# A change to a kernel

A Trainium2 kernel in raw Bass. Each change is traced through the code before it is run; then its result is given, and at the end why.

## The inputs

From the reference program:

~~~python
kernel_name = 'mk_adj_preln_d4_adj_r2_33a170'
~~~

The reference program's inputs, by name, type and shape:

~~~text
x: float32 [16, 512, 256]
adj: bool [16, 512, 512]
L0_gnn_Wq: float32 [256, 256]
L0_gnn_Wk: float32 [256, 256]
L0_gnn_Wv: float32 [256, 256]
L0_gnn_Wo: float32 [256, 256]
L0_gnn_bo: float32 [256]
L1_gnn_gamma: float32 [256]
L1_gnn_beta: float32 [256]
L1_gnn_w_qkv: float32 [1536, 256]
L1_gnn_w_out: float32 [256, 512]
L1_gnn_b_out: float32 [256]
L2_gnn_W: float32 [4, 256, 256]
L2_gnn_bW: float32 [4, 256]
L2_gnn_attn: float32 [4, 256, 256]
L2_gnn_A_w: float32 [256, 1024]
L2_gnn_fc_w: float32 [256, 256]
L2_gnn_g1_w: float32 [256, 256]
L2_gnn_g2_w: float32 [256, 256]
L2_gnn_gbias: float32 [256]
L3_gnn_Wq: float32 [256, 256]
L3_gnn_Wk: float32 [256, 256]
L3_gnn_Wv: float32 [256, 256]
L3_gnn_Wo: float32 [256, 256]
L3_gnn_bo: float32 [256]
~~~

## The kernel

This version passes the check below. Parts that the changes do not touch are left out, as marked.

~~~python
from contextlib import ExitStack
import concourse.bass as bass
from concourse import mybir
ALU = mybir.AluOpType
ACT = mybir.ActivationFunctionType
F32 = mybir.dt.float32
F32R = mybir.dt.float32r
BF16 = mybir.dt.bfloat16
U8 = mybir.dt.uint8
P = 128
BATCHES = 16
ROWS = 512
DIM = 256
RT = ROWS // P
CT = DIM // P
HEAD = 64
GROUP = 4
PER_LOOP = 2
# ... lines 19 to 24 left out
HI, LO = 0, 1
# ... lines 26 to 32 left out
    def sem(name):
        given.append(nc.alloc_semaphore(name=f"{layer}_{name}"))
        return given[-1]
# ... lines 36 to 40 left out
def split_weights(nc, loads, sems):
    staged_in, hi_made, lo_made = sems
    def stage(sync):
        for n, (moves, _, _, _) in enumerate(loads):
            for to, source in moves:
                sync.dma_start(to, source).then_inc(staged_in[n], 16)
# ... lines 47 to 64 left out
def attention_layer(nc, layer, x_in, x_out, adj, w_qkv, w_out, b_out, heads, gamma=None, beta=None):
# ... lines 66 to 72 left out
    H_AHEAD = 4
# ... lines 74 to 77 left out
    def exists(j):
        return 0 <= j < PAIRS_ALL
# ... lines 80 to 85 left out
        at = {}
# ... lines 87 to 103 left out
    def through(*chunk):
        return NUMBER[chunk] + 1
# ... lines 106 to 109 left out
    RING, BANKS = 6, 3
    def bank_of(chunk):
        n = NUMBER[chunk]
        kind, _, part = chunk
        if n < len(BEFORE):
            return n % 4
        return KEY_BANK if kind in "kq" else VALUE_BANK if kind == "v" or part == 0 else LAST_BANK
# ... lines 117 to 123 left out
    with ExitStack() as ctx:
        def sb(name, shape, dt):
            return ctx.enter_context(nc.sbuf_tensor(f"{layer}_{name}", shape, dt))
        def psum(name, shape):
            return ctx.enter_context(nc.psum_tensor(f"{layer}_{name}", shape, F32))
        sem = layer_semaphores(nc, ctx, layer)
# ... lines 130 to 143 left out
        normed_x = sb("normed_x", [P, RT, DIM], F32)
        hT_full = sb("hT_full", [P, CT, ROWS], F32)
# ... lines 146 to 179 left out
        normed_done = sem("normed_done")
        res_ready = sem("res_ready")
        front_done = sem("front_done")
        front_hi = sem("front_hi")
        front_read = sem("front_read")
# ... lines 185 to 206 left out
        with nc.Block() as block:
# ... lines 208 to 219 left out
            def _(sync):
# ... lines 221 to 226 left out
                def store(n):
                    sync.wait_ge(front_read, through("y", n, 1))
# ... lines 229 to 232 left out
                sync.dma_start(bias_row[:], b_out.rearrange("(a c) -> a c", a=1).to_broadcast([P, DIM])).then_inc(consts_in, 16)
# ... lines 234 to 241 left out
                for n in range(BATCHES):
                    if n + 2 < BATCHES:
                        sync.wait_ge(normed_done, n + 1)
# ... lines 245 to 256 left out
            def _(pool):
# ... lines 258 to 273 left out
                def rows_transposed(n):
                    if n > 0:
                        pool.wait_ge(front_done, through("h", n - 1, 1))
# ... lines 277 to 283 left out
                def norm_last(n):
                    pool.wait_ge(mean_var_done, n + 1)
                    if own_norm:
                        nc.gpsimd.tensor_scalar(var_eps[:], mean_var[0][:, :, 1], EPS, EPS, ALU.add, ALU.mult).then_inc(eps_scaled, 1)
                        pool.wait_ge(eps_scaled, n + 1)
                        nc.gpsimd.tensor_tensor(var_eps[:], mean_var[1][:, :, 1], var_eps[:], ALU.add).then_inc(var_eps_done, 1)
                    else:
                        nc.gpsimd.tensor_scalar(var_eps[:], mean_var[0][:, :, 1], EPS, 1.0, ALU.add, ALU.mult).then_inc(var_eps_done, 1)
# ... lines 292 to 300 left out
                    step.then_inc(normed_done, 1)
# ... lines 302 to 306 left out
                def hT_rest(n):
                    for part in range(CT):
                        pool.wait_ge(front_read, through("h", n, part))
# ... lines 310 to 319 left out
                def output_sum(j):
# ... lines 321 to 323 left out
                    nc.gpsimd.tensor_tensor(oT_sum[:], oT_parts[HI][:], oT_parts[LO][:], ALU.add).then_inc(oT_summed, 1)
# ... lines 325 to 373 left out
            def _(act):
                def front(chunk):
                    kind, n, part = chunk
                    act.wait_ge(front_done, through(*chunk))
# ... lines 378 to 397 left out
                def output_hi(j):
                    if j > PAIRS:
                        act.wait_ge(front_done, through("y", (j - PAIRS - 1) // PAIRS, 1))
# ... lines 401 to 457 left out
            def _(dve):
                def front(chunk):
                    kind, n, part = chunk
                    if kind == "y":
                        dve.wait_ge(front_done, through(*chunk))
# ... lines 463 to 465 left out
                        step = nc.vector.tensor_tensor(at, bank(chunk).rearrange("p (t c) -> p t c", t=2), at, ALU.add)
                        step.then_inc(front_read, 1)
                        return
                    dve.wait_ge(front_hi, acted(chunk))
                    if kind == "h" and own_norm:
                        if n > 0:
                            dve.wait_ge(hT_ready, CT * n)
                        step = nc.vector.tensor_scalar(
                            hT_full[:, part], bank(chunk), affine[:, 0, part:part + 1], affine[:, 1, part:part + 1],
                            ALU.mult, ALU.add)
                    elif kind == "h":
                        step = nc.vector.scalar_tensor_tensor(
                            hT[LO][:, n % 2, part], bank(chunk), 0.0, exact(hT[HI][:, n % 2, part]), ALU.max, ALU.subtract)
                    elif kind == "k":
                        step = nc.vector.tensor_tensor(kT[LO][:, n % 2], bank(chunk), exact(kT[HI][:, n % 2]), ALU.subtract)
                    elif kind == "q":
# ... lines 482 to 486 left out
                    step.then_inc(front_read, 1)
# ... lines 488 to 496 left out
                def norm_first(n, step):
                    if step == 0:
                        dve.wait_ge(x_loaded[n % 2], n // 2 * 16 + 16)
                        if n > 0:
                            dve.wait_ge(normed_done, n)
# ... lines 502 to 505 left out
                def norm_again(n, step):
                    if step == 0:
                        dve.wait_ge(centred, n + 1)
                    if step < RT:
                        norm_stats(n, 1, normed_x, step)
                    else:
                        norm_means(n, 1, mean_var_done)
                def mask_scores(j, group, n):
# ... lines 514 to 518 left out
                    nc.vector.tensor_tensor_reduce(
                        probs[:, h % 4, q], scores_ps[:, 2 * m + a], mask[:, b % 2, q], -SCALE, LEAST,
                        ALU.add, ALU.min, row_shift[:, h % 4, q:q + 1],
# ... lines 522 to 532 left out
                def norm_steps(j, a, *steps):
                    first, again = batch_due(j, H_AHEAD + 1 + own_norm), batch_due(j, H_AHEAD + 1)
                    for step in steps:
                        if a == 0 and first is not None:
                            norm_first(first, step)
                        if a == 1 and own_norm and again is not None:
                            norm_again(again, step)
                def slot(h):
# ... lines 541 to 545 left out
                    if exists(j + 1):
# ... lines 547 to 549 left out
                    if exists(j + 1):
# ... lines 551 to 556 left out
                    if exists(j + 1):
# ... lines 558 to 600 left out
            def _(pe):
                def front_hT(chunk):
                    _, n, part = chunk
                    if part == 0:
                        pe.wait_ge(normed_done, n + 1)
                    for q in range(RT):
                        mm = nc.tensor.transpose(bank(chunk)[:, q * P:(q + 1) * P], normed_x[:, q, part * P:(part + 1) * P], ident[:])
                    return mm
                def front_qk(chunk):
                    kind, j, _ = chunk
                    n = j // PAIRS
                    if kind == "k" and j % PAIRS == 0:
                        if own_norm:
                            pe.wait_ge(hT_ready, CT * (n + 1))
                        else:
                            pe.wait_ge(front_read, through("h", n, 1))
                    at = j % PAIRS * P
                    for m, (i, l) in enumerate(PASSES):
                        for t in range(CT):
                            mm = nc.tensor.matmul(bank(chunk), wqkv[i][:, t, 1 if kind == "k" else 0, at:at + P], hT[l][:, n % 2, t],
                                                  start=(m + t == 0), stop=(m == 2 and t == CT - 1))
                    return mm
                def front_v(chunk):
                    _, g, part = chunk
                    n, at = 2 * g // PAIRS, 2 * g % PAIRS * P
                    for m in range(2):
                        q = 2 * part + m
                        for l, (i, j) in enumerate(PASSES):
                            for t in range(CT):
                                mm = nc.tensor.matmul(
                                    bank(chunk)[:, m * DIM:(m + 1) * DIM], hT[i][:, n % 2, t, q * P:(q + 1) * P],
                                    wqkv[j][:, t, 2, at:at + GROUP * HEAD],
                                    start=(l + t == 0), stop=(l == 2 and t == CT - 1))
                    return mm
                def front_y(chunk):
# ... lines 636 to 638 left out
                    for m in range(2):
                        q = 2 * part + m
                        for l, (i, j) in enumerate(PASSES):
                            for p in range(PAIRS):
                                mm = nc.tensor.matmul(
                                    bank(chunk)[:, m * DIM:(m + 1) * DIM],
                                    oT[i][:, (n * PAIRS + p) % (PAIRS + 1), q * P:(q + 1) * P], wout[j][:, p],
                                    start=(l + p == 0), stop=(l == 2 and p == PAIRS - 1))
                    return mm
                FRONTS = {"h": front_hT, "k": front_qk, "q": front_qk, "v": front_v, "y": front_y}
                def front(chunk, j=-1, a=0):
                    if bank_of(chunk) in MASKED_AT:
                        last = 4 * (2 * min(j + 1, PAIRS_ALL - 1) + (a if exists(j + 1) else 1))
                        pe.wait_ge(masked, last + MASKED_AT[bank_of(chunk)])
                    if bank_before(chunk):
                        pe.wait_ge(front_read, bank_before(chunk))
                    FRONTS[chunk[0]](chunk).then_inc(front_done, 1)
                def scores(j, group):
                    read = through("q", j, 0)
                    first = 4 * (2 * j + group)
                    for m in range(2):
                        if first > 0:
                            pe.wait_ge(masked, first - 1 + m)
                        for number in ((KEY_BANK,), (VALUE_BANK, LAST_BANK))[m]:
                            read = max(read, bank_read(number, j - 1, group))
                        pe.wait_ge(front_read, read)
                        q = 2 * group + m
                        for n, (i, l) in enumerate(PASSES):
                            for a in range(2):
                                own = slice(a * HEAD, (a + 1) * HEAD)
                                mm = nc.tensor.matmul(
                                    scores_ps[:, 2 * m + a], qT[i][own, j % 2, q * P:(q + 1) * P], kT[l][own, j % 2],
                                    start=(n == 0), stop=(n == 2))
                                if n == 2:
                                    mm.then_inc(scores_done, 1)
                def transpose(h, t):
                    if not is_head(h):
                        return
                    if t == 0:
                        pe.wait_ge(probs_ready, 4 * h + 4 + 2 * (1 - h % 2))
                        if h == 0:
                            pe.wait_ge(front_read, len(BEFORE))
# ... lines 681 to 683 left out
                    for q in range(RT):
                        mm = nc.tensor.transpose(pT_ps[:, i % BANKS, q * P:(q + 1) * P],
                                                 probs[:, h % 4, q, t * P:(t + 1) * P], ident[:])
                    mm.then_inc(pT_done, 1)
                def times_values(h, t):
                    if not is_head(h):
                        return
                    if t == 0:
                        if h % GROUP == 0:
                            pe.wait_ge(front_read, through("v", h // GROUP, 1))
# ... lines 694 to 696 left out
                    for i in (HI, LO):
                        mm = nc.tensor.matmul(oT_ps[:], v_sb[:, h // GROUP % 2, t, h % GROUP], pT[i][:, (RT * h + t) % RING],
                                              start=(t == 0 and i == HI), stop=(t == RT - 1 and i == LO))
                    if t == RT - 1:
                        mm.then_inc(oT_done, 1)
                def slot(h):
# ... lines 703 to 707 left out
                    if exists(j + 1):
# ... lines 709 to 736 left out
def gated_layer(nc, layer, x_in, x_out, adj_t, w_rows, w_cols, attn_t, b_heads, mix, small, gate_bias):
    HEADS = w_rows.shape[1]
    GR = DIM + 1
# ... lines 740 to 743 left out
    with ExitStack() as ctx:
        sem = layer_semaphores(nc, ctx, layer)
        def sb(name, shape, dt, to=ctx):
            return to.enter_context(nc.sbuf_tensor(f"{layer}_{name}", shape, dt))
        w_sb = [sb(f"w{i}", [P, CT, HEADS * DIM], F32R) for i in (HI, LO)]
        gw_sb = [sb(f"gw{i}", [P, CT, HEADS, DIM], F32R) for i in (HI, LO)]
# ... lines 750 to 756 stand in the diff
        ident = sb("ident", [P, P], F32)
        minus_half = sb("minus_half", [P, RT], F32)
        x_sb = sb("x_sb", [P, PER_LOOP, RT, DIM], F32)
        res = sb("res", [P, PER_LOOP, RT, DIM], F32)
        adj_sb = sb("adj_sb", [P, PER_LOOP, RT, ROWS], U8)
        stats = sb("stats", [P, RT, 6], F32)
        mean_var = sb("mean_var", [P, RT, 2], F32)
        var_eps = sb("var_eps", [P, RT], F32)
        rstd = sb("rstd", [P, RT], F32)
        normed_x = sb("normed_x", [P, RT, DIM], F32)
        x_loaded = [sem(f"x_loaded{i}") for i in range(PER_LOOP)]
        adj_loaded = [sem(f"adj_loaded{i}") for i in range(PER_LOOP)]
        res_loaded = [sem(f"res_loaded{i}") for i in range(PER_LOOP)]
        stats_done = sem("stats_done")
        mean_var_done = sem("mean_var_done")
# ... lines 772 to 777 stand in the diff
        adj_src = adj_t.rearrange(rows, p=P)
        with ExitStack() as pre:
            w_stage = sb("w_stage", [P, CT * HEADS * DIM], F32, pre)
            mix_stage = sb("mix_stage", [P, HEADS * CT * DIM], F32, pre)
            small_stage = sb("small_stage", [P, 3 * CT * DIM], F32, pre)
            wb = sb("wb", [P, CT, HEADS, GR], F32, pre)
            attn_sb = sb("attn_sb", [P, CT, HEADS, DIM], F32, pre)
            aw = sb("aw", [P, CT, HEADS, GR], F32, pre)
# ... lines 786 to 788 left out
            banks = pre.enter_context(nc.psum_tensor(f"{layer}_banks", [P, 2 * HEADS, ROWS], F32))
# ... lines 790 to 794 left out
            rest_hi = sem("rest_hi")
            rest_lo = sem("rest_lo")
            ident_made = sem("ident_made")
            ones_made = sem("ones_made")
            aw_done = sem("aw_done")
            aw_kept = sem("aw_kept")
            gw_done = sem("gw_done")
# ... lines 802 to 807 stand in the diff
                ([(w_stage[:].rearrange("p (t n) -> p t n", t=CT), w_cols.rearrange("(t p) n -> p t n", p=P))],
                 w_stage[:], *(w[:].rearrange("p t n -> p (t n)") for w in w_sb)),
            ], (staged_in[0:1], weights_hi, weights_lo))
            stage_rest, make_rest_hi, make_rest_lo = split_weights(nc, [
                ([(mix_stage[:].rearrange("p (t n) -> p t n", t=HEADS * CT), mix.rearrange("(t p) n -> p t n", p=P))],
                 mix_stage[:], *(w[:].rearrange("p t n -> p (t n)") for w in mix_sb)),
# ... lines 814 to 817 left out
            with nc.Block() as block:
                @block.sync
                def _(sync):
                    with nc.allow_non_contiguous_dma(reason="columns of biases"):
                        sync.dma_start(attn_sb[:], attn_t.rearrange("(t p) h o -> p t h o", p=P)).then_inc(rows_in, 16)
                        for t in range(CT):
                            sync.dma_start(wb[:, t, :, 0:DIM], w_rows[t * P:(t + 1) * P]).then_inc(rows_in, 16)
                            sync.dma_start(wb[:, t, :, DIM], b_heads[:, t * P:(t + 1) * P].rearrange("h p -> p h")).then_inc(rows_in, 16)
                        sync.dma_start(x_sb[:, 0], x_src[0]).then_inc(x_loaded[0], 16)
                        stage_w(sync)
                        sync.dma_start(wh_bias[:], b_heads.rearrange("h o -> (h o)").rearrange("(a n) -> a n", a=1).to_broadcast([P, HEADS * DIM])).then_inc(biases_in, 16)
# ... lines 829 to 838 left out
                def _(pool):
# ... lines 840 to 842 left out
                    nc.gpsimd.tensor_scalar(var_eps[:], mean_var[:, :, 1], EPS, 1.0, ALU.add, ALU.mult).then_inc(var_eps_done, 1)
# ... lines 844 to 847 left out
                def _(pe):
                    pe.wait_ge(rows_in, 80)
                    for h in range(HEADS):
                        for o in range(CT):
                            for t in range(CT):
                                mm = nc.tensor.matmul(banks[:, h * CT + o, 0:GR], attn_sb[:, t, h, o * P:(o + 1) * P],
                                                      wb[:, t, h], start=(t == 0), stop=(t == CT - 1))
                            mm.then_inc(aw_done, 1)
                    for h in range(HEADS):
# ... lines 857 to 866 stand in the diff
                                nc.tensor.matmul(banks[:, 0, i * HEADS + h:i * HEADS + h + 1], wb[:, t, h, i * P:(i + 1) * P],
                                                 aw[:, t, h, DIM:GR], start=(t == 0), stop=(t == CT - 1))
                    pe.wait_ge(b_attn_b_made, 1)
                    pe.wait_ge(ones_made, 1)
                    for t in range(CT):
                        mm = nc.tensor.matmul(banks[:, 1, 0:HEADS], ones[:], b_attn_b[:, t], start=(t == 0), stop=(t == CT - 1))
                    mm.then_inc(vectors_done, 1)
                @block.scalar
                def _(act):
                    make_w_hi(act)
                    for h in range(HEADS):
                        for i in range(CT):
                            act.wait_ge(gw_done, h * CT + i + 1)
                            nc.scalar.activation(gw_sb[HI][:, i, h], banks[:, h * CT + i, 0:DIM], ACT.Copy).then_inc(gw_hi, 1)
# ... lines 881 to 884 left out
                def _(dve):
# ... lines 886 to 893 left out
                    for h in range(HEADS):
                        for o in range(CT):
                            dve.wait_ge(aw_done, h * CT + o + 1)
                            nc.vector.tensor_copy(aw[:, o, h], banks[:, h * CT + o, 0:GR]).then_inc(aw_kept, 1)
                    dve.wait_ge(rstd_done, 1)
                    for q in range(RT):
                        step = nc.vector.tensor_scalar(normed_x[:, q], x_sb[:, 0, q], mean_var[:, q, 0:1],
                                                       rstd[:, q:q + 1], ALU.subtract, ALU.mult)
                    step.then_inc(normed_done, 1)
                    make_w_lo(dve)
                    dve.wait_ge(rows_in, 80)
                    dve.wait_ge(aw_kept, HEADS * CT)
                    nc.vector.tensor_tensor(b_attn_b[:], wb[:, :, :, DIM], aw[:, :, :, DIM], ALU.mult).then_inc(b_attn_b_made, 1)
                    for h in range(HEADS):
# ... lines 908 to 921 stand in the diff
        wh_full = sb("wh_full", [P, RT, DIM], F32)
        wh = [sb(f"wh{i}", [P, 2, RT, DIM], F32R) for i in (HI, LO)]
        a_full = sb("a_full", [P, RT, ROWS], F32)
        a_sb = [sb(f"a{i}", [P, RT, ROWS], F32R) for i in (HI, LO)]
        hpT = [sb(f"hpT{i}", [P, CT, ROWS], F32R) for i in (HI, LO)]
        ha_full = sb("ha_full", [P, CT, ROWS], F32)
        ha = [sb(f"ha{i}", [P, CT, ROWS], F32R) for i in (HI, LO)]
        hf_full = sb("hf_full", [P, CT, ROWS], F32)
        hf = [sb(f"hf{i}", [P, CT, ROWS], F32R) for i in (HI, LO)]
        gate = sb("gate", [P, CT, ROWS], F32)
        def psum(name, shape):
            return ctx.enter_context(nc.psum_tensor(f"{layer}_{name}", shape, F32))
        scores_ps = psum("scores_ps", [P, 2, ROWS])
        front_ps = psum("front_ps", [P, 2, ROWS])
        hp_ps = psum("hp_ps", [P, CT, ROWS])
        ha_ps = psum("ha_ps", [P, CT, ROWS])
        stored = [sem(f"stored{i}") for i in range(PER_LOOP)]
        passed = sem("passed")
        front_done = sem("front_done")
        front_read = sem("front_read")
# ... lines 942 to 953 left out
        hp_done = sem("hp_done")
        hp_hi = sem("hp_hi")
        hp_lo = sem("hp_lo")
        ha_done = sem("ha_done")
        ha_hi = sem("ha_hi")
        ha_lo = sem("ha_lo")
# ... lines 960 to 966 stand in the diff
                if s == 0:
                    at[1] += [("gate", 0, b - 1)]
                    at[2] += [("gate", 1, b - 1)]
# ... lines 970 to 976 stand in the diff
                elif s == 3:
                    at[2] += [("hf", 1, b)]
            def there(chunk):
                kind, _, to = chunk
                return 0 <= to < (HEADS_ALL if kind in "gw" else BATCHES)
            return [[c for c in point if there(c)] for point in at]
        LAST = HEADS_ALL + HEADS
        chunks = [(n, c) for n in range(-1, LAST) for point in side_work(n) for c in point]
        def before(kinds, n, c):
            at = chunks.index((n, c))
            return sum(x[0] in kinds for _, x in chunks[:at])
# ... lines 988 to 994 stand in the diff
        def times(it, each, value):
            return it * each + value
        def exists(n):
            return n < HEADS_ALL
        def parity(n):
            return n // HEADS % PER_LOOP
# ... lines 1001 to 1008 left out
        with nc.Block() as block:
            @block.sync
            def _(sync):
# ... lines 1012 to 1014 left out
                with sync.Fori(0, LOOPS - 1) as it:
                    for b in range(PER_LOOP):
                        own_wait(sync, normed_done, times(it, PER_LOOP, b + 1), passed)
# ... lines 1018 to 1029 left out
            def _(pool):
                def rstd_step(it, b):
                    own_wait(pool, mean_var_done, times(it, PER_LOOP, b + 1), passed)
                    nc.gpsimd.tensor_scalar(var_eps[:], mean_var[:, :, 1], EPS, 1.0, ALU.add, ALU.mult).then_inc(var_eps_done, 1)
                    pool.wait_ge(var_eps_done, times(it, PER_LOOP, b + 1))
                    nc.gpsimd.tensor_tensor(rstd[:], var_eps[:], minus_half[:], ALU.pow).then_inc(rstd_done, 1)
                def side(it, n, c):
                    kind, part, to = c
                    acted = times(it, per_loop(BY_ACT), before(BY_ACT, n, c) + 1)
                    if kind == "w":
                        pool.wait_ge(front_act, acted)
                        at = slice(2 * part, 2 * part + 2)
                        nc.gpsimd.tensor_tensor(wh[LO][:, to % 2, at], wh_full[:, at], exact(wh[HI][:, to % 2, at]),
                                                ALU.subtract).then_inc(wh_ready, 1)
                    elif kind == "gate":
                        pool.wait_ge(front_act, acted)
                        nc.gpsimd.tensor_tensor(hf_full[:, part], hf_full[:, part], ha_full[:, part],
                                                ALU.subtract).then_inc(difference_done, 1)
# ... lines 1048 to 1050 left out
                def slot(it, n):
                    if n % HEADS == 0 and exists(n + HEADS):
                        rstd_step(it, n // HEADS + 1)
                    work = side_work(n)
                    for t in range(RT):
                        if exists(n + 1):
                            tanh_rest(it, n + 1, t)
                        for c in work[t] if t else []:
                            side(it, n, c)
                for c in side_work(-1)[0]:
                    side(0, -1, c)
# ... lines 1062 to 1065 left out
            def _(act):
                def side(it, n, c):
                    kind, part, to = c
                    bank = front_ps[:, before(ALL, n, c) % 2]
                    done = times(it, per_loop(ALL), before(ALL, n, c) + 1)
                    if kind == "h":
                        act.wait_ge(front_done, done)
                        nc.scalar.activation(hT[HI][:, to % PER_LOOP, part], bank, ACT.Relu).then_inc(front_act, 1)
                    elif kind == "g":
                        act.wait_ge(front_done, done)
                        nc.scalar.activation(gT[HI][:, to % 2, part], bank, ACT.Identity,
                                             bias=g_bias[:, part, to % HEADS:to % HEADS + 1]).then_inc(front_act, 1)
                    elif kind == "w":
                        at = slice(2 * part, 2 * part + 2)
                        act.wait_ge(front_read, done)
                        nc.scalar.activation(wh[HI][:, to % 2, at], wh_full[:, at], ACT.Copy).then_inc(front_act, 1)
                    elif kind == "gate":
                        act.wait_ge(front_done, done)
                        nc.scalar.activation(gate[:, part], bank, ACT.Tanh, scale=0.5,
                                             bias=half_gate_bias[:, part:part + 1]).then_inc(front_act, 1)
                    elif kind == "hf":
                        act.wait_ge(front_done, done)
                        nc.scalar.activation(hf[HI][:, part], bank, ACT.Copy).then_inc(front_act, 1)
# ... lines 1089 to 1093 left out
                def slot(it, n):
                    work = side_work(n)
                    for c in work[0]:
                        side(it, n, c)
                    for t in range(RT):
                        if t == RT - 1 and exists(n):
# ... lines 1100 to 1102 left out
                        if exists(n + 1):
# ... lines 1104 to 1109 left out
                        for c in work[t] if t else []:
                            side(it, n, c)
                for c in side_work(-1)[0]:
                    side(0, -1, c)
# ... lines 1114 to 1117 left out
            def _(dve):
# ... lines 1119 to 1125 left out
                    for q in range(RT):
                        step = nc.vector.bn_aggr(mean_var[:, q], stats[:, q])
                    step.then_inc(mean_var_done, 1)
                def norm_last(it, b):
                    dve.wait_ge(rstd_done, times(it, PER_LOOP, b + 1))
                    for q in range(RT):
# ... lines 1132 to 1137 stand in the diff
                    done = times(it, per_loop(ALL), before(ALL, n, c) + 1)
# ... lines 1139 to 1153 stand in the diff
                            gT[LO][:, to % 2, part], bank, g_bias[:, part, to % HEADS:to % HEADS + 1],
                            exact(gT[HI][:, to % 2, part]), ALU.add, ALU.subtract).then_inc(front_read, 1)
                    elif kind == "w":
                        if to > 0:
                            dve.wait_ge(wh_ready, times(it, SLOTS * 2, 2 * to))
                        dve.wait_ge(front_done, done)
                        h = to % HEADS
                        bias = wh_bias[:, h * DIM:(h + 1) * DIM].unsqueeze(1).to_broadcast([P, 2, DIM])
                        nc.vector.tensor_tensor(wh_full[:, 2 * part:2 * part + 2], bank.rearrange("p (t o) -> p t o", t=2),
                                                bias, ALU.add).then_inc(front_read, 1)
                    elif kind == "gate":
                        dve.wait_ge(front_act, acted)
                        dve.sem_inc(front_read, 1)
                    elif kind == "back":
                        p, at = to % PER_LOOP, slice(2 * part, 2 * part + 2)
                        dve.wait_ge(front_done, done)
                        dve.wait_ge(res_loaded[p], times(it, 16, to // PER_LOOP * 16 + 16))
                        nc.vector.tensor_tensor(res[:, p, at], bank.rearrange("p (t o) -> p t o", t=2), res[:, p, at],
                                                ALU.add).then_inc(added, 1)
                        dve.wait_ge(added, times(it, PER_LOOP * 2, to * 2 + part + 1))
                        dve.sem_inc(front_read, 1)
                    elif kind == "hf":
                        dve.wait_ge(front_act, acted)
                        nc.vector.tensor_tensor(hf[LO][:, part], bank, exact(hf[HI][:, part]), ALU.subtract)
                        nc.vector.tensor_copy(hf_full[:, part], bank).then_inc(front_read, 1)
                def mix_gate(it, b):
                    for part in range(CT):
                        dve.wait_ge(difference_done, times(it, PER_LOOP * CT, b * CT + part + 1))
                        nc.vector.scalar_tensor_tensor(gate[:, part], gate[:, part], 1.0, hf_full[:, part],
                                                       ALU.add, ALU.mult).then_inc(opened, 1)
                    for part in range(CT):
                        dve.wait_ge(opened, times(it, PER_LOOP * CT, b * CT + part + 1))
                        nc.vector.scalar_tensor_tensor(gate[:, part], gate[:, part], 0.5, ha_full[:, part],
                                                       ALU.mult, ALU.add).then_inc(mixed, 1)
                def mask_scores(it, n, t):
# ... lines 1189 to 1194 stand in the diff
                    nc.vector.scalar_tensor_tensor(a_full[:, t], scores_ps[:, t % 2], s_sb[:, p, t, h:h + 1], adj_sb[:, p, t],
                                                   ALU.add, ALU.mult).then_inc(masked, 1)
                def slot(it, n):
                    ahead = n % HEADS == 0 and exists(n + HEADS)
                    work = side_work(n)
                    for c in work[0]:
                        side(it, n, c)
                    if ahead:
                        norm_first(it, n // HEADS + 1)
                    for t in range(RT):
                        if t == RT - 1 and exists(n):
# ... lines 1206 to 1209 left out
                        if exists(n + 1):
                            mask_scores(it, n + 1, t)
                        if t == 1 and ahead:
                            norm_last(it, n // HEADS + 1)
                        if t == 0 and n % HEADS == 0 and 0 < n <= HEADS_ALL:
                            for i in range(CT):
                                dve.wait_ge(ha_hi, times(it, PER_LOOP * CT, (n // HEADS - 1) * CT + i + 1))
                                nc.vector.tensor_tensor(ha[LO][:, i], ha_ps[:, i], exact(ha[HI][:, i]), ALU.subtract).then_inc(ha_lo, 1)
                        if t == 0 and n % HEADS == 1 and n > HEADS:
# ... lines 1219 to 1225 stand in the diff
                slots(dve, slot)
            @block.tensor
            def _(pe):
                def three_passes(out, pairs):
                    for n, (i, j) in enumerate(PASSES):
                        for m, (left, right) in enumerate(pairs):
                            mm = nc.tensor.matmul(out, left[i], right[j], start=(n + m == 0),
                                                  stop=(n == 2 and m == len(pairs) - 1))
                    return mm
                def halves(pair, *at):
                    return [x[(slice(None), *at)] for x in pair]
                def side(it, n, c):
                    kind, part, to = c
                    number = before(ALL, n, c)
                    bank = front_ps[:, number % 2]
                    if number >= 2:
                        pe.wait_ge(front_read, times(it, per_loop(ALL), number - 1))
                    at = slice(part * P, (part + 1) * P)
                    b = to % PER_LOOP if kind not in "gw" else parity(to)
                    if kind == "h":
                        if part == 0:
# ... lines 1247 to 1258 stand in the diff
                        mm = three_passes(bank, [(halves(gw_sb, t, to % HEADS, at), halves(hT, b, t)) for t in range(CT)])
                    elif kind == "w":
                        h = to % HEADS
                        for m in range(2):
                            q = 2 * part + m
                            mm = three_passes(bank[:, m * DIM:(m + 1) * DIM], [
                                (halves(hT, b, t, slice(q * P, (q + 1) * P)), halves(w_sb, t, slice(h * DIM, (h + 1) * DIM)))
                                for t in range(CT)])
                    elif kind == "hf":
                        mm = three_passes(bank, [(halves(small_sb, FC, t, at), halves(hT, b, t)) for t in range(CT)])
                    elif kind == "gate":
                        if part == 0:
                            pe.wait_ge(ha_lo, times(it, PER_LOOP * CT, (to + 1) * CT))
                            pe.wait_ge(front_read, times(it, per_loop(ALL), through(ALL, to, "hf", 1)))
                        mm = three_passes(bank, [(halves(small_sb, G1, t, at), halves(hf, t)) for t in range(CT)]
                                          + [(halves(small_sb, G2, t, at), halves(ha, t)) for t in range(CT)])
                    elif kind == "back":
                        pe.wait_ge(mixed, times(it, PER_LOOP * CT, (to + 1) * CT))
                        for m in range(2):
                            q = 2 * part + m
                            for t in range(CT):
                                mm = nc.tensor.transpose(bank[:, m * DIM + t * P:m * DIM + (t + 1) * P],
                                                         gate[:, t, q * P:(q + 1) * P], ident[:])
                    mm.then_inc(front_done, 1)
                def scores(it, n, t):
                    if t == 0:
                        pe.wait_ge(front_read, times(it, per_loop(ALL), through(ALL, n, "g", 1)))
# ... lines 1286 to 1291 left out
                def times_wh(it, n, t):
# ... lines 1293 to 1297 left out
                    for o in range(CT):
                        for m, (i, j) in enumerate(PASSES):
                            mm = nc.tensor.matmul(hp_ps[:, o], wh[i][:, n % 2, t, o * P:(o + 1) * P], a_sb[j][:, t],
                                                  start=(t == 0 and m == 0), stop=(t == RT - 1 and m == 2))
                    if t == RT - 1:
                        mm.then_inc(hp_done, 1)
                def mix_head(it, n):
# ... lines 1305 to 1308 left out
                    for o in range(CT):
                        for m, (i, j) in enumerate(PASSES):
                            for t in range(CT):
                                mm = nc.tensor.matmul(
                                    ha_ps[:, o], mix_sb[i][:, h * CT + t, o * P:(o + 1) * P], hpT[j][:, t],
                                    start=(h == 0 and m + t == 0), stop=(h == HEADS - 1 and m == 2 and t == CT - 1))
                    if h == HEADS - 1:
                        mm.then_inc(ha_done, 1)
                def slot(it, n):
                    work = side_work(n)
                    for c in work[0]:
                        side(it, n, c)
                    for t in range(RT):
                        if exists(n):
                            times_wh(it, n, t)
                        if exists(n + 1):
                            scores(it, n + 1, t)
                        if t == 0 and n > 0 and exists(n - 1):
                            mix_head(it, n - 1)
                        for c in work[t] if t else []:
                            side(it, n, c)
                for c in side_work(-1)[0]:
                    side(0, -1, c)
# ... lines 1332 to 1376 left out
~~~

## The check

Each version is built for the chip and then run in the instruction-level simulator with its race detector on. The run must end, and the outputs must be finite and agree with the reference within bounds. A version can fail by a data race, a semaphore race, a deadlock, NaN or inf, wrong values, a read of memory that it has not written, or a refusal by the build. The simulator fills memory that was never written with NaN and refuses most reads of bytes that still belong to an earlier tile.

## Change 1, to the kernel above

~~~diff
--- before.py
+++ after.py
@@ -750,7 +750,8 @@
         mix_sb = [sb(f"mix{i}", [P, HEADS * CT, DIM], F32R) for i in (HI, LO)]
         small_sb = [sb(f"small{i}", [P, 3, CT, DIM], F32R) for i in (HI, LO)]
         wh_bias = sb("wh_bias", [P, HEADS * DIM], F32)
-        s_weights = sb("s_weights", [P, CT, HEADS], F32)
+        s_rows = sb("s_rows", [P, HEADS, DIM], F32)
+        s_products = sb("s_products", [P, 2, DIM], F32)
         g_bias = sb("g_bias", [P, CT, HEADS], F32)
         s_bias = sb("s_bias", [P, HEADS], F32)
         half_gate_bias = sb("half_gate_bias", [P, CT], F32)
@@ -772,6 +773,8 @@
         var_eps_done = sem("var_eps_done")
         rstd_done = sem("rstd_done")
         normed_done = sem("normed_done")
+        positive = sem("positive")
+        s_done = sem("s_done")
         rows = "b (t p) c -> b p t c"
         x_src = x_in.rearrange(rows, p=P)
         x_dst = x_out.rearrange(rows, p=P)
@@ -802,6 +805,7 @@
             gw_hi = sem("gw_hi")
             gw_lo = sem("gw_lo")
             b_attn_b_made = sem("b_attn_b_made")
+            s_rows_done = sem("s_rows_done")
             vectors_done = sem("vectors_done")
             vectors_kept = sem("vectors_kept")
             stage_w, make_w_hi, make_w_lo = split_weights(nc, [
@@ -857,10 +861,15 @@
                         pe.wait_ge(aw_kept, CT * (h + 1))
                         for i in range(CT):
                             for t in range(CT):
-                                mm = nc.tensor.matmul(banks[:, h * CT + i, 0:GR], aw[:, t, h, i * P:(i + 1) * P],
-                                                      wb[:, t, h], start=(t == 0), stop=(t == CT - 1))
+                                mm = nc.tensor.matmul(banks[:, h * CT + i, 0:DIM], aw[:, t, h, i * P:(i + 1) * P],
+                                                      wb[:, t, h, 0:DIM], start=(t == 0), stop=(t == CT - 1))
                             mm.then_inc(gw_done, 1)
-                    pe.wait_ge(gw_lo, CT)
+                    pe.wait_ge(gw_lo, CT * HEADS)
+                    for h in range(HEADS):
+                        for t in range(CT):
+                            mm = nc.tensor.matmul(banks[:, 2 + h, 0:DIM], wb[:, t, h, DIM:GR].to_broadcast([P, P]),
+                                                  aw[:, t, h, 0:DIM], start=(t == 0), stop=(t == CT - 1))
+                    mm.then_inc(s_rows_done, 1)
                     for i in range(CT):
                         for h in range(HEADS):
                             for t in range(CT):
@@ -908,14 +917,14 @@
                         for i in range(CT):
                             bank = banks[:, h * CT + i]
                             dve.wait_ge(gw_hi, h * CT + i + 1)
-                            nc.vector.tensor_copy(s_weights[:, i, h:h + 1], bank[:, DIM:GR])
                             nc.vector.tensor_tensor(gw_sb[LO][:, i, h], bank[:, 0:DIM], exact(gw_sb[HI][:, i, h]), ALU.subtract).then_inc(gw_lo, 1)
+                    dve.wait_ge(s_rows_done, 1)
+                    nc.vector.tensor_copy(s_rows[:], banks[:, 2:2 + HEADS, 0:DIM]).then_inc(vectors_kept, 1)
                     dve.wait_ge(vectors_done, 1)
                     nc.vector.tensor_copy(g_bias[:].rearrange("p i h -> p (i h)"), banks[:, 0, 0:CT * HEADS])
                     nc.vector.tensor_copy(s_bias[:], banks[:, 1, 0:HEADS]).then_inc(vectors_kept, 1)
                     make_rest_lo(dve)
-                    dve.wait_ge(vectors_kept, 1)
-        hT_full = sb("hT_full", [P, CT, ROWS], F32)
+                    dve.wait_ge(vectors_kept, 2)
         hT = [sb(f"hT{i}", [P, PER_LOOP, CT, ROWS], F32R) for i in (HI, LO)]
         s_sb = sb("s_sb", [P, PER_LOOP, RT, HEADS], F32)
         gT = [sb(f"gT{i}", [P, 2, CT, ROWS], F32R) for i in (HI, LO)]
@@ -960,7 +969,7 @@
         def side_work(n):
             b, s = n // HEADS, n % HEADS
             if n == -1:
-                at = [[("h", 0, 0), ("h", 1, 0), ("s", 0, 0), ("g", 0, 0), ("g", 1, 0), ("g", 0, 1), ("g", 1, 1),
+                at = [[("h", 0, 0), ("h", 1, 0), ("g", 0, 0), ("g", 1, 0), ("g", 0, 1), ("g", 1, 1),
                        ("w", 0, 0), ("w", 1, 0)], [], [], []]
             else:
                 at = [[("g", 0, n + 2), ("g", 1, n + 2)], [("w", 0, n + 1)], [("w", 1, n + 1)], []]
@@ -970,7 +979,7 @@
                 elif s == 1:
                     at[1] += [("h", 0, b + 1)]
                     at[2] += [("h", 1, b + 1)]
-                    at[3] += [("s", 0, b + 1), ("back", 0, b - 1)]
+                    at[3] += [("back", 0, b - 1)]
                 elif s == 2:
                     at[1] += [("back", 1, b - 1)]
                     at[2] += [("hf", 0, b)]
@@ -988,7 +997,7 @@
         def through(kinds, n, kind, part):
             at = next(i for i, (_, c) in enumerate(chunks) if c == (kind, part, n))
             return sum(x[0] in kinds for _, x in chunks[:at + 1])
-        ALL = ("h", "s", "g", "w", "gate", "back", "hf")
+        ALL = ("h", "g", "w", "gate", "back", "hf")
         BY_ACT = ("h", "g", "w", "gate", "hf")
         def per_loop(kinds):
             return sum(c[0] in kinds for n, c in chunks if FIRST <= n < FIRST + SLOTS)
@@ -1132,6 +1141,20 @@
                         step = nc.vector.tensor_scalar(normed_x[:, q], x_sb[:, b % PER_LOOP, q], mean_var[:, q, 0:1],
                                                        rstd[:, q:q + 1], ALU.subtract, ALU.mult)
                     step.then_inc(normed_done, 1)
+                def rows_positive(it, b):
+                    dve.wait_ge(normed_done, times(it, PER_LOOP, b + 1))
+                    nc.vector.tensor_scalar(normed_x[:], normed_x[:], 0.0, None, ALU.max).then_inc(positive, 1)
+                def row_products(it, b, q):
+                    if q == 0:
+                        dve.wait_ge(positive, times(it, PER_LOOP, b + 1))
+                    for h in range(HEADS):
+                        if h % 2 == 0 and b + q + h > 0:
+                            dve.wait_ge(s_done, times(it, PER_LOOP * RT * 2, (b * RT + q) * 2 + h // 2))
+                        step = nc.vector.tensor_tensor_reduce(
+                            s_products[:, h % 2], normed_x[:, q], s_rows[:, h], 1.0, s_bias[:, h:h + 1], ALU.mult, ALU.add,
+                            s_sb[:, b % PER_LOOP, q, h:h + 1])
+                        if h % 2 == 1:
+                            step.then_inc(s_done, 1)
                 def side(it, n, c):
                     kind, part, to = c
                     bank = front_ps[:, before(ALL, n, c) % 2]
@@ -1139,15 +1162,9 @@
                     acted = times(it, per_loop(BY_ACT), before(BY_ACT, n, c) + 1)
                     if kind == "h":
                         dve.wait_ge(front_act, acted)
-                        nc.vector.tensor_scalar(hT_full[:, part], bank, 0.0, None, ALU.max)
                         nc.vector.scalar_tensor_tensor(hT[LO][:, to % PER_LOOP, part], bank, 0.0,
                                                        exact(hT[HI][:, to % PER_LOOP, part]),
                                                        ALU.max, ALU.subtract).then_inc(front_read, 1)
-                    elif kind == "s":
-                        dve.wait_ge(front_done, done)
-                        nc.vector.tensor_tensor(
-                            s_sb[:, to % PER_LOOP], bank[:, 0:RT * HEADS].rearrange("p (t h) -> p t h", t=RT),
-                            s_bias[:].unsqueeze(1).to_broadcast([P, RT, HEADS]), ALU.add).then_inc(front_read, 1)
                     elif kind == "g":
                         dve.wait_ge(front_act, acted)
                         nc.vector.scalar_tensor_tensor(
@@ -1189,6 +1206,7 @@
                     p, h = parity(n), n % HEADS
                     if h == 0 and t == 0:
                         dve.wait_ge(adj_loaded[p], times(it, 16, n // HEADS // PER_LOOP * 16 + 16))
+                        dve.wait_ge(s_done, times(it, PER_LOOP * RT * 2, RT * 2 * (n // HEADS + 1)))
                     if n > 0:
                         dve.wait_ge(tanh_lo, times(it, SLOTS * RT, (n - 1) * RT + t + 1))
                     dve.wait_ge(scores_done, times(it, SLOTS * RT, n * RT + t + 1))
@@ -1219,7 +1237,18 @@
                             mix_gate(it, n // HEADS - 1)
                         for c in work[t] if t else []:
                             side(it, n, c)
-                for c in side_work(-1)[0]:
+                        if n % HEADS == 2 and exists(n + HEADS - 2):
+                            if t == 0:
+                                rows_positive(it, n // HEADS + 1)
+                            row_products(it, n // HEADS + 1, t)
+                first = side_work(-1)[0]
+                for c in first[0:CT]:
+                    side(0, -1, c)
+                rows_positive(0, 0)
+                for q in range(RT):
+                    side(0, -1, first[CT + q])
+                    row_products(0, 0, q)
+                for c in first[CT + RT:]:
                     side(0, -1, c)
                 for t in range(RT):
                     mask_scores(0, 0, t)
@@ -1247,12 +1276,6 @@
                             pe.wait_ge(normed_done, times(it, PER_LOOP, to + 1))
                         for q in range(RT):
                             mm = nc.tensor.transpose(bank[:, q * P:(q + 1) * P], normed_x[:, q, at], ident[:])
-                    elif kind == "s":
-                        pe.wait_ge(front_read, times(it, per_loop(ALL), through(ALL, to, "h", 1)))
-                        for q in range(RT):
-                            for t in range(CT):
-                                mm = nc.tensor.matmul(bank[:, q * HEADS:(q + 1) * HEADS], hT_full[:, t, q * P:(q + 1) * P],
-                                                      s_weights[:, t], start=(t == 0), stop=(t == CT - 1))
                     elif kind == "g":
                         if to % HEADS == 0 and part == 0:
                             pe.wait_ge(front_read, times(it, per_loop(ALL), through(ALL, to // HEADS, "h", 1)))
~~~

### Trace

1. The diff in order.
 - Allocation: `s_weights` goes; `s_rows` [P,4,256] and `s_products` [P,2,256] arrive.
 - Semaphores `positive`, `s_done`, `s_rows_done` are added.
 - PE setup: gw matmuls narrow from GR to DIM columns, the wait becomes `gw_lo` at `CT * HEADS`, and broadcast matmuls fill banks 2 to 5.
 - DVE setup: the `s_weights` copy goes, the `s_rows` copy comes, and the `vectors_kept` wait becomes 2. `hT_full` is dropped.
 - `side_work` and `ALL` lose "s".
 - DVE gains `rows_positive` and `row_products`, loses the `hT_full` write and the "s" branch. `mask_scores` gains an `s_done` wait, and slot and prologue call the new functions.
 - PE loses its "s" branch.

2. Sizes. `banks` has `2 * HEADS` banks of 512 fp32, and PSUM has eight, so the figures fit HEADS = 4; CT = 2 and RT = 4. Does SBUF still hold it?
 - Weights: w, gw and mix take 16384 each, small_sb 12288: 61440.
 - wh_bias 4096, s_rows 4096, s_products 2048, small vectors and ident 584: 72264.
 - x_sb 8192, res 8192, adj_sb 4096, statistics 160, normed_x 4096: 97000.
 - Main part: hT, gT, wh and a take 16384 each, 65536. wh_full, ha_full, hf_full and gate take 16384 together, a_full 8192, hpT, ha and hf 24576, s_sb 128: 114816.
 - Total 211816 bytes. The Trainium skill's SBUF page gives 224 KiB less 16 KiB of scratch, 212992. About 1176 bytes remain, and small alignment padding fits. Any tensor in left-out lines is not visible. The printed allocations fit.

3. Are the new setup products right? Formerly column DIM of gw was the sum over p,t of `aw[p,t,h,i] * wb[p,t,h,DIM]`. Now `wb[:, t, h, DIM:GR].to_broadcast([P, P])` is stationary and `aw[:, t, h, 0:DIM]` moves, so every output partition holds that same sum at column i. Both are fp32 in SBUF; K = 128, M = 128, N = 256, and the partition dimension is unchanged by the zero-step columns. `aw` is complete because PE already waited `aw_kept` 8 at h = 3, and `wb` is covered by `rows_in` 80.

4. Banks 2 to 5 previously held gw of h = 1 and 2. Can the new write overtake a reader? DVE increments `gw_lo` once per (h,i), totalling 8, each after `gw_hi` for that bank. PE waits for 8, so ACT and DVE are finished with all eight. DVE then waits `s_rows_done` 1 and copies banks 2 to 5, while PE writes only banks 0 and 1. No bank is shared. The increment rides the last matmul, and matmuls complete in program order. There is no cycle: neither the gw reads nor the `s_rows` copy waits for `vectors_done`.

5. Groups in bank 0 remain sequential, t = 0 starting and t = 1 ending, so clearing bits between groups harms nothing. The first `vectors_kept` increment follows the `s_rows` copy and the second follows `s_bias`; DVE waits 2 before setup ends. Left-out lines do not show another waiter. `g_bias` is written before the second increment.

6. Removing "s" changes front bank parity. Per batch there were 2 h, 1 s, 8 g, 8 w, 2 gate, 2 back and 2 hf = 25, or 50 per loop. Now there are 24, or 48 per loop. Is `before(...) % 2` still constant across loop trips? Yes, since 48 is even. The bank index and every `front_done` and `front_read` count are derived from `ALL`, on each engine that uses them. `BY_ACT` never held "s".

7. The "s" branch carried a `front_read` wait through h part 1. The first "g" of a batch has the same wait, and it comes before every w of that batch on PE. At slot 1 come both h chunks, at slot 2 the first g, at slot 3 the first w. So hT readers stay ordered.

8. `rows_positive` rewrites `normed_x` in place. Could PE still be transposing it? For batch 1, h parts 0 and 1 run at slot 1, t = 1 and 2. DVE handles each only after `front_act`, which ACT raises after `front_done`. `rows_positive` runs at slot 2, t = 0. In the prologue `first[0:CT]` has both h chunks ahead of it. Both transposes are therefore complete. It also waits `normed_done` b+1, closing the DVE read-after-write that the Trainium skill's Vector page warns about.

9. `row_products`, batch 0, q = 0: it waits `positive` 1; h = 0 and 1 use products slots 0 and 1, then `s_done` becomes 1. h = 2 waits 1, h = 3 brings 2. q = 1, h = 0 waits 2. Last q ends at 8. Batch 1 at q = 0, h = 0 waits 8 and ends at 16. With `it` the step is 2 * 4 * 2 = 16, matching two batches per trip. Final batch 15 gives 128. Scratch rewrites are all behind waits.

10. Operand form: the passing call has scale, initial value, two operations, accumulator output in the same places. Here scale is 1.0, initial `s_bias[:, h:h+1]`, then mult and add. Does a pointer serve as initial value? The Vector page allows [P,1] scalar operands, but the builder's signature is not printed. Values then are relu(x) dot s_rows plus bias, at row q*128+p, equal to the former `s_sb`. All operands are fp32 in SBUF starting at partition 0.

11. `mask_scores` for batch 0 waits 8, met in the prologue. For batch 1, called at slot 3, it waits 16, met at slot 2. `exists(n + HEADS - 2)` at n = 2 tests 4; at n = 62 it tests 64 and skips the absent batch 16, if HEADS_ALL is 64. Batch 2's `norm_last`, at slot 4, follows that `s_done` wait, so `normed_x` has no pending reader. Writing s_sb of parity b+1 follows batch b−1's reads on the same queue, with later completion waits between.

12. Prologue order: eight chunks, two h, then `first[2..5]` interleaved with q = 0..3, then two w. Order matches ACT and PE, and the added DVE steps wait only on DVE's own semaphores. PE may be delayed but not blocked.

13. No printed line leads to a failure. The riskiest new access is the in-place relu of `normed_x`, closed by `dve.wait_ge(front_act, acted)` in the h chunks. The residual doubts are the pointer initial value and the roughly 1,200 spare bytes. The forecast is a pass.

Verdict before the run: it passes the check (chance of passing: 81 in 100).

### Result

The version passed the check. It also gave the right result on a Trainium2 chip.

## Why change 1 passed

A near version failed with a data race:

~~~text
RaceCondition: Single-core race (core 0)
WRITE(L2_s_products) without proper synchronization with prior op WRITE(L2_s_products) which is DVE instruction #3532, but this WRITE is only synchronized with DVE instructions through #3530.
[cut]
~~~

From that version to this one:

~~~diff
--- before.py
+++ after.py
@@ -752,5 +752,5 @@
         wh_bias = sb("wh_bias", [P, HEADS * DIM], F32)
         s_rows = sb("s_rows", [P, HEADS, DIM], F32)
-        s_products = sb("s_products", [P, DIM], F32)
+        s_products = sb("s_products", [P, 2, DIM], F32)
         g_bias = sb("g_bias", [P, CT, HEADS], F32)
         s_bias = sb("s_bias", [P, HEADS], F32)
@@ -1149,9 +1149,11 @@
                         dve.wait_ge(positive, times(it, PER_LOOP, b + 1))
                     for h in range(HEADS):
+                        if h % 2 == 0 and b + q + h > 0:
+                            dve.wait_ge(s_done, times(it, PER_LOOP * RT * 2, (b * RT + q) * 2 + h // 2))
                         step = nc.vector.tensor_tensor_reduce(
-                            s_products[:], normed_x[:, q], s_rows[:, h], 1.0, s_bias[:, h:h + 1], ALU.mult, ALU.add,
+                            s_products[:, h % 2], normed_x[:, q], s_rows[:, h], 1.0, s_bias[:, h:h + 1], ALU.mult, ALU.add,
                             s_sb[:, b % PER_LOOP, q, h:h + 1])
-                    if q == RT - 1:
-                        step.then_inc(s_done, 1)
+                        if h % 2 == 1:
+                            step.then_inc(s_done, 1)
                 def side(it, n, c):
                     kind, part, to = c
@@ -1205,5 +1207,5 @@
                     if h == 0 and t == 0:
                         dve.wait_ge(adj_loaded[p], times(it, 16, n // HEADS // PER_LOOP * 16 + 16))
-                        dve.wait_ge(s_done, times(it, PER_LOOP, n // HEADS + 1))
+                        dve.wait_ge(s_done, times(it, PER_LOOP * RT * 2, RT * 2 * (n // HEADS + 1)))
                     if n > 0:
                         dve.wait_ge(tanh_lo, times(it, SLOTS * RT, (n - 1) * RT + t + 1))
~~~

The easiest place to break is the discarded product output of `tensor_tensor_reduce`. Each call writes it, and the next calls write it again on the same engine. No other instruction reads it, but the checker still wants each rewrite ordered after the earlier write.

Here `s_products[:, h % 2]` gives two slots. The line `dve.wait_ge(s_done, times(it, PER_LOOP * RT * 2, (b * RT + q) * 2 + h // 2))` runs before every even h except the very first, and every odd h increments `s_done`. At batch 0, q = 0, h = 2 waits for 1, which covers h = 0 and 1, so slots 0 and 1 are both free. At q = 1, h = 0 waits for 2, which covers h = 2 and 3. Batch 0 ends at 8 and a loop trip adds 16. `mask_scores` waits for `RT * 2 * (n // HEADS + 1)`, again 8 for batch 0.

The near version wrote one `s_products[:]` for all four heads and incremented only after the last q, with no wait between heads. Its message is a write of `L2_s_products` against DVE instruction #3532, synchronized only through #3530. Likely both are neighbouring head reductions; the message does not name h. The deciding rule, that queue order alone does not synchronize two DVE writes, comes from the message. Whether the near version harms a chip was not run.

The trace in hindsight. The forecast was right. Step 9 decided it: it ran `s_done` through 1, 2, 8, 16 and 128 and found the scratch rewrites behind waits. It did not spell out that the wait at even h also covers the odd h after it, since both earlier writes precede the same increment. Step 13 ranked the in-place relu as riskiest; the near run shows the scratch tensor as the place that did break. Step 10 left open whether `s_bias[:, h:h + 1]` may be the initial value, and step 2 whether the left-out allocations fit in the remaining bytes, roughly 1,200 by the page's figure; the passing build and the right result on the chip settle both for this kernel.

To carry over. When a fused reduction with an unused full-size output is added in a loop, treat that output as a written buffer: count its slots and check that a completion wait separates each rewrite from the previous write to the same slot, even on one engine.
